# A change to a kernel

A Trainium2 kernel in raw Bass. Each change is traced through the code before it is run; then its result is given, and at the end why.

## The inputs

From the reference program:

~~~python
kernel_name = 'mk_flamingo_gated_d4_seqx_r8_942a25'
~~~

The reference program's inputs, by name, type and shape:

~~~text
x: float32 [32, 128, 128]
ctx_1024: float32 [32, 128, 128]
mask_BxSxS2_if1: int32 [32, 128, 128]
mask_1x1xSxS2_bf1: bool [1, 1, 128, 128]
g_xattn: float32 [4]
g_ffn: float32 [4]
L0_xattn_w_q: float32 [128, 128]
L0_xattn_w_k: float32 [128, 128]
L0_xattn_w_v: float32 [128, 128]
L0_xattn_w_o: float32 [128, 128]
L0_xattn_b_o: float32 [128]
L0_ffn_gate_w: float32 [8, 128]
L0_ffn_gate_bias: float32 [8]
L0_ffn_w1: float32 [8, 128, 128]
L0_ffn_w3: float32 [8, 128, 128]
L0_ffn_w2: float32 [8, 128, 128]
L0_ffn_sw1: float32 [256, 128]
L0_ffn_sw3: float32 [256, 128]
L0_ffn_sw2: float32 [128, 256]
L1_xattn_Wq: float32 [128, 128]
L1_xattn_bq: float32 [128]
L1_xattn_Wk: float32 [128, 128]
L1_xattn_bk: float32 [128]
L1_xattn_Wv: float32 [128, 128]
L1_xattn_bv: float32 [128]
L1_xattn_Wo: float32 [128, 128]
L1_xattn_bo: float32 [128]
L1_ffn_Wq: float32 [16, 64, 128]
L1_ffn_Wk: float32 [16, 64, 128]
L1_ffn_Wv: float32 [8, 64, 128]
L1_ffn_Ws: float32 [16, 8, 128]
L1_ffn_Wd: float32 [16, 8, 128]
L1_ffn_Wo: float32 [8, 128, 64]
L2_xattn_ig_kernel: float32 [384, 4]
L2_xattn_ig_bias: float32 [4]
L2_xattn_fg_kernel: float32 [384, 4]
L2_xattn_fg_bias: float32 [4]
L2_xattn_outnorm_weight: float32 [4, 32]
L2_ffn_w1: float32 [512, 128]
L2_ffn_conv_w: float32 [512, 1, 3]
L2_ffn_conv_b: float32 [512]
L2_ffn_w2: float32 [128, 512]
L3_xattn_Wq: float32 [128, 128]
L3_xattn_bq: float32 [128]
L3_xattn_Wk: float32 [128, 128]
L3_xattn_bk: float32 [128]
L3_xattn_Wv: float32 [128, 128]
L3_xattn_bv: float32 [128]
L3_xattn_Wo: float32 [128, 128]
L3_xattn_bo: float32 [128]
L3_xattn_W1: float32 [128, 512]
L3_xattn_b1: float32 [512]
L3_xattn_W2: float32 [512, 128]
L3_xattn_b2: float32 [128]
L3_xattn_ln1_g: float32 [128]
L3_xattn_ln1_b: float32 [128]
L3_xattn_ln2_g: float32 [128]
L3_xattn_ln2_b: float32 [128]
L3_ffn_gate_w: float32 [16, 128]
L3_ffn_bias_e: float32 [16]
L3_ffn_up_w: float32 [16, 64, 128]
L3_ffn_down_w: float32 [16, 128, 64]
L3_ffn_shared_up: float32 [256, 128]
L3_ffn_shared_down: float32 [128, 256]
~~~

## The kernel

This version passes the check below. Parts that the changes do not touch are left out, as marked.

~~~python
import itertools
from contextlib import ExitStack
import numpy as np
import concourse.bass as bass
from concourse import mybir
F32 = mybir.dt.float32
BF16 = mybir.dt.bfloat16
I32 = mybir.dt.int32
U8 = mybir.dt.uint8
ALU = mybir.AluOpType
ACT = mybir.ActivationFunctionType
AX = mybir.AxisListType
B, S, D = 32, 128, 128
G = 2
LANES = 2
TURNS = B // (G * LANES)
T = G * S
H, DH = 16, 8
HQ = 4
NEG = -1.0e30
LN_EPS = 1e-5
E0, F0 = 8, 2
# ... lines 23 to 26 left out
TG = S // 16
E3, I3 = 16, 64
ROUND = 1.5 * 2.0 ** 23
A0, M0, A1, SW, ML, CF, WA, M3 = range(8)
TURN, SHIFT = 39873, 1339
BEATS_PE = (
# ... lines 33 to 43 left out
BEATS_ACT = (
# ... lines 45 to 51 left out
BEATS_DVE = (
# ... lines 53 to 62 left out
BEATS_POOL = (
    56292, 62108, 65236, 78903, 83359, 84939, 84939, 88197, 90116, 92203, 92980,)
BEATS_SP = (
    -178284, -178284, -178193, -178193, -177326, -177326, -177326, -177009, -177009, -176487, -175517, -168289, -168289,
    -167984, -167955, -167955, -167775, -166618, -166580, -166580, -160674, -145843,)
SPARES = (
# ... lines 69 to 90 left out
class Signal:
    def __init__(self, sems, per):
        self.sems, self.per = sems, per
    def __getitem__(self, k):
        return self.sems[k]
    def n(self, i, j=0):
        return i * self.per + j + 1
class Ticks:
    def __init__(self, sems):
        self.sems, self.n = sems, [0] * len(sems)
    def __getitem__(self, k):
        return self.sems[k]
    def up(self, k):
        self.n[k] += 1
        return self.sems[k]
def weight_columns():
    sizes = dict(
# ... lines 108 to 114 left out
        f1_3=F3, fb1_3=F3 // 128, f2_3=F3, g1_3=128, b1_3=128, g2_3=128, b2_3=128,
        gw3=E3, gb3=E3, up3=10 * 128, down3=10 * 128,
    )
    at, cols = 0, {}
    for name, n in sizes.items():
        cols[name] = (at, n)
        at += n
    return cols, at
COLS, NCOLS = weight_columns()
ROWS_STEPS = 9
BIAS_ROWS = dict(bo0=(0, 0, 128), bv1=(0, 128, 128), bo1=(0, 256, 128), bv3=(0, 384, 128), bo3=(32, 0, 128),
                 fb2_3=(32, 128, 128), convb=(64, 0, F2), gb2=(96, 0, 2 * NH2))
def b3(ap, n=G):
    return ap.rearrange("p (b c) -> p b c", b=n)
def bc(ap, axis, n):
    a = ap.unsqueeze(axis)
    shape = list(a.shape)
    shape[axis] = n
    return a.broadcast_to(shape)
def cols(n, width=128):
    return slice(n * width, (n + 1) * width)
def build(nc, x_in, ctx_in, ctxT_in, mask0_in, mask1_in, w_in, pick_in, out):
    with ExitStack() as ctx:
        def sb(name, cols, dt=F32, parts=128):
            return ctx.enter_context(nc.sbuf_tensor(name, [parts, cols], dt))
        def pair(name, cols, dt=F32):
            return [sb(f"{name}_{k}", cols, dt) for k in range(LANES)]
        def sem(name):
            return ctx.enter_context(nc.semaphore(name))
        def signal(name, per):
            return Signal([sem(f"{name}_{k}") for k in range(LANES)], per)
        s_w0, s_w1, s_w2 = sem("w0_loaded"), sem("w1_loaded"), sem("w2_loaded")
        s_clear, s_setup, s_gates, s_rows = sem("clear"), sem("setup"), sem("gates"), sem("rows")
        s_wsum, s_wtot, s_wscale, s_quant = sem("wsum"), sem("wtot"), sem("wscale"), sem("quant")
        ctx_ld, x_ld, out_st = signal("ctx_ld", 48), signal("x_ld", 16), signal("out_st", 16)
        x_up = signal("x_up", 8)
        ve, pw = signal("ve", 11), signal("pw", 11)
        xn_ok, xnT_ps, xnT_ok = signal("xn_ok", 9), signal("xnT_ps", 12), signal("xnT_ok", 12)
        y_ps = signal("y_ps", 8)
        k_ps, k_ok, v_ps, v_ok, q_ps, q_ok = (signal(n, 3) for n in ("k_ps", "k_ok", "v_ps", "v_ok", "q_ps", "q_ok"))
        s_ps, nm_ok, p_ok = signal("s_ps", 25), signal("nm_ok", 25), signal("p_ok", 25)
        pT_ps, pT_ok, o_ps = signal("pT_ps", 25), signal("pT_ok", 25), signal("o_ps", 25)
        ov_ok, ot_ps, o_ok = signal("ov_ok", 4), signal("ot_ps", 4), signal("o_ok", 5)
        lg_ps, lg_ok, sg_ok = signal("lg_ps", 4), signal("lg_ok", 2), signal("sg_ok", 5)
        ac_ps, th_ok, h_ok = signal("ac_ps", 22), signal("th_ok", 12), signal("h_ok", 20)
        gp_ok, gT_ps, gT_ok = signal("gp_ok", 2), signal("gT_ps", 2), signal("gT_ok", 2)
        wd_ps, hw_ok = signal("wd_ps", 16), signal("hw_ok", 16)
        tile_ps, tile_ok = signal("tile_ps", 22), signal("tile_ok", 22)
        mx_ok, oa_ok = signal("mx_ok", 3), signal("oa_ok", 8)
        mx_st, sc_ld, dx_ok = signal("mx_st", 48), signal("sc_ld", 16), signal("dx_ok", 3)
        pv_st, pv_ld, mc_ld = ([signal(f"{n}{b}", 16) for b in range(G)] for n in ("pv_st", "pv_ld", "mc_ld"))
        vm_ps, vm_ok, ut_ps, ut_ok = (signal(n, 2) for n in ("vm_ps", "vm_ok", "ut_ps", "ut_ok"))
        vm_ld, o_ld = ([signal(f"{n}{b}", 16) for b in range(G)] for n in ("vm_ld", "o_ld"))
        vm_st, o_st = signal("vm_st", 32), signal("o_st", 64)
        dg_ok, a_ps, an_ok, d_ok = signal("dg_ok", 2), signal("a_ps", 3), signal("an_ok", 3), signal("d_ok", 3)
        c_ps, c_ok, cT_ps, cT_ok = signal("c_ps", 2), signal("c_ok", 4), signal("cT_ps", 4), signal("cT_ok", 4)
        h_ps = signal("h_ps", 1)
        vt, at, = Ticks([sem(f"dve_step_{k}") for k in range(LANES)]), Ticks([sem(f"act_step_{k}") for k in range(LANES)])
        banks = [ctx.enter_context(nc.psum_tensor(f"banks{i}", [128, 1024], F32)) for i in range(4)]
        wt = sb("w_sb", NCOLS)
        def w(name, a=0, b=None):
            start, n = COLS[name]
            return wt[:, start + a:start + (n if b is None else b)]
        m1_ld = sb("m1_ld", 128, U8)
        identb, ones, causb = sb("identb", 128, BF16), sb("ones", 128), sb("causb", 128, BF16)
        mb1 = w("rows", 0, 64).bitcast(BF16)
        pickb, rowsb = sb("pickb", 4 * 128, BF16), sb("rowsb", 512, BF16)
        tg = sb("tg", 8)
        half = sb("half", 8)
        bq1s = sb("bq1s", 2)
        wstat = sb("wstat", 8)
        wconv = w("conv")
        w2b = w("cw1", 0, F2 // 2).bitcast(BF16)
        ident = w("ident")
        pick0b = sb("pick0b", E0, BF16)
        pick3b = sb("pick3b", E3 // 2 * 128, BF16)
        qk = pair("qk", 2 * 8 * T)
        gpart = pair("gpart", G * 128, BF16)
        gateT = pair("gateT", T, BF16)
        m_ld, mb0 = pair("m_ld", T, I32), pair("mb0", T, BF16)
        ctxN, ctxT, xn, xnT = (pair(n, T) for n in ("ctxN", "ctxT", "xn", "xnT"))
        x = [pair(f"x{turn}", T) for turn in range(2)]
        va, oa = pair("va", G * H * D1 + D1), pair("oa", G * H * D1)
        va3 = [v[:, :].rearrange("p (n d) -> p n d", d=D1) for v in va]
        gs, gm, gt = (pair(n, G * 256) for n in ("gs", "gm", "gt"))
        tmp, PP = pair("tmp", 1024), pair("PP", 2048)
        P, PT = [p[:, 0:1024] for p in PP], [p[:, 1024:2048] for p in PP]
        mixd, seld = pair("mixd", G * TG * 64), pair("seld", G * 2 * TG * 32)
        pick_ld = tmp[0][:, 0:E3 // 2 * 128]
        mixc, selc = [g[:, 0:256] for g in gt], [g[:, 256:512] for g in gt]
        pv1, pvR = P, [o[:, 1024:2048] for o in oa]
        vr = [(PT[k], tmp[k][:, :]) for k in range(LANES)]
        def scratch(name, *shape):
            return [nc.dram_tensor(f"{name}_{k}", (G, S) + shape, F32).ap() for k in range(LANES)]
        pv_d, mix_d, sel_d, v_d, o_d = (scratch(n, m) for n, m in (("pv_d", 512), ("mix_d", 128), ("sel_d", 128), ("v_d", 1024),
                                                                    ("o_d", 1024)))
        nm = pair("nm", 16)
        st, mv = pair("st", 6 * G), pair("mv", 2 * G)
        sm, tp = pair("sm", 32), pair("tp", 64)
        y_st = [w("cw2", k * T, (k + 1) * T) for k in range(LANES)]
        bkm = sb("bkm", 4)
        nwt = w("nw2")
        oTu = [o[:, 1024:1536] for o in oa]
        qT = [g[:, 0:T] for g in gs]
        oT = xnT
        th = [[t[:, cols(n, T)] for n in range(4)] for t in tmp]
        th2 = [[t[:, cols(n, F2)] for n in range(G)] for t in tmp]
        gw1, gw2 = [o[:, 0:512] for o in oa], [o[:, 512:1024] for o in oa]
        r2 = [v[:, 0:G * F2 // 2].bitcast(BF16) for v in va]
        r2T = [v[:, G * F2 // 2:G * F2].bitcast(BF16) for v in va]
        xqT = [g[:, 0:G * 130].rearrange("p (b t) -> p b t", t=130) for g in gt]
        def bank(k, n):
            return banks[2 * k + n // 2][:, cols(n % 2, 512)]
        def start_bias(pe, acc, name, copies=G):
            row, col, n = BIAS_ROWS[name]
            moving = rowsb[:, col:col + n]
            return pe.matmul(acc, pickb[:, cols(row // 32)], bc(moving, 1, copies) if copies > 1 else moving, start=True,
                             stop=False, skip_group_check=True)
        spares = [itertools.cycle(SPARES) for _ in range(LANES)]
        def spare(pe, k, n, c=0):
            for _ in range(next(spares[k])):
                pe.matmul(bank(k, n)[:, cols(c, T)], identb[:, :], bc(identb[:, :], 1, G), start=True, stop=True,
                          skip_group_check=True)
        def pe_turn(pe, k, i, j, src, n):
            spare(pe, k, n)
            pe.wait_ge(xn_ok[k], xn_ok.n(i, j))
            for b in range(G):
                e = pe.transpose(bank(k, n)[:, cols(b)], src[:, cols(b)], ident)
            e.then_inc(xnT_ps[k], 1)
        def pe_small_attention(pe, k, i, s):
            stage = (A0, A1)[s]
            wq, wk, wv, wo = (w(n + str(s)) for n in ("wq", "wk", "wv", "wo"))
            yield
            spare(pe, k, 3)
            if s == 0:
                pe.wait_ge(ctx_ld[k], 48 * (i + 1))
            if i + s:
                pe.wait_ge(x_up[k], x_up.n(i, stage - 1))
            pe.matmul(bank(k, 0)[:, 0:T], wk, ctxT[k][:, :], start=True, stop=True).then_inc(k_ps[k], 1)
            if s == 1:
                start_bias(pe, bank(k, 1)[:, 0:T], "bv1")
            for b in range(G):
                e = pe.matmul(bank(k, 1)[:, cols(b)], ctxT[k][:, cols(b)], wv, start=s == 0, stop=True, skip_group_check=s == 1)
            e.then_inc(v_ps[k], 1)
            yield
            pe_turn(pe, k, i, (XN_A0, XN_A1)[s], xn[k], 2)
            yield
            spare(pe, k, 3)
            pe.wait_ge(xnT_ok[k], xnT_ok.n(i, (XT_A0, XT_A1)[s]))
            pe.matmul(bank(k, 3)[:, 0:T], wq, xnT[k][:, :], start=True, stop=True).then_inc(q_ps[k], 1)
            km = qk[k][:, 0:G * 512].rearrange("p (b n) -> p b n", b=G)
            v4 = va[k][:, 0:G * H * 32].rearrange("p (b h d) -> p b h d", b=G, h=H)
            mask = [mb0[k][:, cols(b)] if s == 0 else mb1[:, :] for b in range(G)]
            def scores(p):
                b, first = p // 2, 2 * (p % 2)
                if p == 0:
                    spare(pe, k, 2)
                    pe.wait_ge(q_ok[k], q_ok.n(i, s))
                    pe.wait_ge(k_ok[k], k_ok.n(i, s))
                    pe.wait_ge(v_ok[k], v_ok.n(i, s))
                for c in range(2):
                    if p:
                        pe.wait_ge(p_ok[k], p_ok.n(i, 8 * s + 2 * p - 2 + c))
                    pe.matmul(bank(k, c), identb[:, :], bc(mask[b], 1, HQ), start=True, stop=False, skip_group_check=True)
                for c in range(2):
                    rows = cols(first + c, 32)
                    pe.matmul(bank(k, c), qT[k][rows, cols(b)], km[rows, b, :], start=False, stop=True,
                              skip_group_check=True).then_inc(s_ps[k], 1)
            def values(u):
                b, g = divmod(u, 4)
                if u == 4:
                    pe.wait_ge(ov_ok[k], ov_ok.n(i, 2 * s))
                if g < 3:
                    spare(pe, k, 3, 1)
                pe.wait_ge(pT_ok[k], pT_ok.n(i, 8 * s + u))
                for j in range(HQ):
                    e = pe.matmul(bank(k, 3)[32 * j:32 * j + 32, cols(g)], v4[:, b, HQ * g + j, :],
                                  PT[k][:, 512 * (u % 2) + 128 * j:][:, 0:128], start=True, stop=True,
                                  tile_position=(0, 32 * j))
                e.then_inc(o_ps[k], 1)
            def turn_out(b):
                n = 2 * b
                spare(pe, k, n)
                pe.wait_ge(ov_ok[k], ov_ok.n(i, 2 * s + b))
                for g in range(4):
                    e = pe.transpose(bank(k, n)[:, cols(g)], oTu[k][:, cols(g)], ident)
                e.then_inc(ot_ps[k], 1)
            for u in range(10):
                if 1 <= u < 9:
                    yield
                    pe_turn_map(pe, k, i, 8 * s, u - 1)
                if u in (0, 2, 4, 6):
                    yield
                    scores(u // 2)
                if u == 9:
                    yield
                    turn_out(0)
                if u >= 2:
                    yield
                    values(u - 2)
            yield
            turn_out(1)
            yield
            pe.wait_ge(o_ok[k], o_ok.n(i, 2 * s))
            spare(pe, k, 0)
            pe.wait_ge(o_ok[k], o_ok.n(i, 2 * s + 1))
            for b in range(G):
                e = pe.transpose(bank(k, 0)[:, cols(b)], oa[k][:, cols(b)], ident)
            e.then_inc(xnT_ps[k], 1)
            yield
            spare(pe, k, 1)
            if i + s == 0:
                pe.wait_ge(s_rows, ROWS_STEPS)
            start_bias(pe, bank(k, 1)[:, 0:T], ("bo0", "bo1")[s])
            pe.wait_ge(xnT_ok[k], xnT_ok.n(i, (XT_O0, XT_O1)[s]))
            for b in range(G):
                e = pe.matmul(bank(k, 1)[:, cols(b)], oT[k][:, cols(b)], wo, start=False, stop=True, skip_group_check=True)
            e.then_inc(y_ps[k], 1)
        def pe_turn_map(pe, k, i, first, u):
            if u >= 1:
                pe.wait_ge(pT_ok[k], pT_ok.n(i, first + u - 1))
            spare(pe, k, 2)
            pe.wait_ge(p_ok[k], p_ok.n(i, first + u))
            for j in range(HQ):
                e = pe.transpose(bank(k, 2)[:, cols(j)], P[k][:, 512 * (u % 2) + 128 * j:][:, 0:128], ident)
            e.then_inc(pT_ps[k], 1)
        def pe_mixture0(pe, k, i):
            yield
            pe_turn(pe, k, i, XN_M0, xn[k], 0)
            if i == 0 and k == 0:
                pe.wait_ge(s_wsum, 3)
                pe.matmul(bank(k, 3)[:, 0:2], ones[:, :], wstat[:, 2:4], start=True, stop=True).then_inc(s_wtot, 1)
            yield
            spare(pe, k, 2)
            pe.wait_ge(xnT_ok[k], xnT_ok.n(i, XT_M0))
            for b in range(G):
                e = pe.matmul(bank(k, 1)[:, cols(b, E0)], xnT[k][:, cols(b)], w("gw0"), start=True, stop=True)
            e.then_inc(lg_ps[k], 1)
            for n in range(E0 + F0):
                yield
# ... lines 355 to 369 left out
        def pe_turn_gates(pe, k, i, s):
            pe.wait_ge(gp_ok[k], gp_ok.n(i, s))
            bb = bank(k, 2)[:, 0:T // 2].bitcast(BF16)
            for b in range(G):
                e = pe.transpose(bb[:, cols(b)], gpart[k][:, cols(b)], identb[:, :])
            e.then_inc(gT_ps[k], 1)
        def pe_weighed_sum(pe, k, i, s, sel, weight):
            def widen(n):
                if n == 0:
                    spare(pe, k, 1)
                    pe.wait_ge(gT_ok[k], gT_ok.n(i, s))
                if n >= 3:
                    pe.wait_ge(hw_ok[k], hw_ok.n(i, 8 * s + n - 3))
                pe.matmul(bank(k, (1, 3, 2)[n % 3])[:, 0:T], sel[n], gateT[k][:, :], start=True,
                          stop=True).then_inc(wd_ps[k], 1)
            def add(n):
                if n < 8:
                    pe.wait_ge(hw_ok[k], hw_ok.n(i, 8 * s + n))
                for b in range(G):
                    e = pe.matmul(bank(k, 0)[:, cols(b)], qk[k][:, n * T + b * 128:n * T + (b + 1) * 128],
                                  w(weight, n * 128, (n + 1) * 128), start=n == 8 and b == 0, stop=n == 7, skip_group_check=True)
                return e
            yield
            pe.wait_ge(h_ok[k], h_ok.n(i, 10 * s + 9))
# ... lines 394 to 403 left out
        def pe_switched_attention(pe, k, i):
# ... lines 405 to 427 left out
            def scores(p):
# ... lines 429 to 433 left out
                else:
                    pe.wait_ge(p_ok[k], p_ok.n(i, 16 + 2 * p - 1))
                for j in range(HQ):
                    c = (HQ * half + j) * T + b * 128
                    for r in range(2):
                        rows = cols(r, 64)
                        e = pe.matmul(bank(k, r)[:, cols(j)], qA[rows, c:c + 128], kA[rows, c:c + 128],
                                      start=j == 0, stop=True, skip_group_check=True)
                        if j == HQ - 1:
                            e.then_inc(s_ps[k], 1)
            def mix_values(b):
# ... lines 445 to 449 left out
                for g in range(TG):
                    for r in range(4):
                        rows = cols(r, 32)
                        e = pe.matmul(bank(k, 2 + r // 2)[cols(r % 2, 64), cols(g, 64)],
                                      mixd[k][rows, cols(b * TG + g, 64)], pvR[k][rows, cols(b * TG + g, 64)],
                                      start=True, stop=True, skip_group_check=True, tile_position=(32 * r, 64 * (r % 2)))
                e.then_inc(vm_ps[k], 1)
            def values(u):
                b, g = divmod(u, 4)
                if u >= 1:
                    pe.wait_ge(oa_ok[k], oa_ok.n(i, u - 1))
                spare(pe, k, 3)
                pe.wait_ge(pT_ok[k], pT_ok.n(i, 16 + u))
                if g == 0:
                    pe.wait_ge(vm_ld[b][k], 16 * (i + 1))
                for j in range(HQ):
                    n = b * H + 8 * (g // 2) + 2 * j + g % 2
                    e = pe.matmul(bank(k, 3)[:, cols(j)], PT[k][:, 512 * (u % 2) + 128 * j:][:, 0:128],
                                  va3[k][:, n:G * H + 1:G * H - n, :], start=True, stop=True)
                e.then_inc(o_ps[k], 1)
            def mix_outputs(b):
                if b == 0:
# ... lines 472 to 474 left out
                for g in range(TG):
                    for half in range(2):
                        for r in range(2):
                            rows = cols(r, 64)
                            e = pe.matmul(bank(k, r)[cols(half, 64), cols(b * TG + g, 32)],
                                          va[k][rows, cols(b * 16 + half * TG + g, 64)],
                                          seld[k][rows, cols(b * 16 + half * TG + g, 32)],
                                          start=True, stop=True, skip_group_check=True, tile_position=(64 * r, 64 * half))
                e.then_inc(ut_ps[k], 1)
            def project_out(b):
                spare(pe, k, 2, 1)
                pe.wait_ge(ut_ok[k], ut_ok.n(i, b))
                uT = tmp[k][:, cols(b, 512)].rearrange("p (e q) -> p e q", e=E1)
                for n in range(E1):
                    for half in range(2):
                        rows = cols(half, 64)
                        e = pe.matmul(bank(k, 2)[rows, cols(b)], uT[rows, n, :], w("so1", n * 128, (n + 1) * 128)[rows, :],
                                      start=n == 0, stop=n == E1 - 1, skip_group_check=True, tile_position=(64 * half, 64 * half))
                return e
            yield
            scores(0)
# ... lines 496 to 519 left out
        def pe_mlstm(pe, k, i):
            NGK = 2 * NH2
            v4 = va[k][:, 0:G * NH2 * (DH2 + 1)].rearrange("p (b h d) -> p b h d", b=G, h=NH2)
            lg = [bank(k, 1)[:, cols(b, NGK)] for b in range(G)]
            def maps(s):
                for b in range(G):
                    for j in range(2):
                        rows = cols(2 * s + j, 32)
                        e = pe.matmul(bank(k, 2 + j)[:, cols(2 * s + b)], xnT[k][rows, cols(b)], ctxT[k][rows, cols(b)],
                                      start=True, stop=True, skip_group_check=True)
                e.then_inc(c_ps[k], 1)
# ... lines 531 to 549 left out
            for s in range(2):
                yield
                spare(pe, k, s)
                pe.wait_ge(dg_ok[k], dg_ok.n(i, s))
                pe.matmul(bank(k, s), identb[:, :], bc(causb[:, :], 1, HQ), start=True, stop=False, skip_group_check=True)
                pe.matmul(bank(k, s), ones[:, :], tmp[k][:, cols(s, 512)], start=False, stop=True,
                          skip_group_check=True).then_inc(a_ps[k], 1)
            for s in range(2):
# ... lines 558 to 560 left out
                pe.wait_ge(c_ok[k], c_ok.n(i, s))
                for j in range(HQ):
                    e = pe.transpose(bank(k, s)[:, cols(j)], P[k][:, 512 * s + 128 * j:][:, 0:128], ident)
                e.then_inc(cT_ps[k], 1)
            for s in range(2):
# ... lines 566 to 569 left out
                for j in range(2):
                    for b in range(G):
                        n = 2 * j + b
                        e = pe.matmul(bank(k, 2)[:, (4 * s + n) * 33:(4 * s + n + 1) * 33], PT[k][:, 512 * s + 128 * n:][:, 0:128],
                                      v4[:, b, 2 * s + j, :], start=True, stop=True)
            e.then_inc(h_ps[k], 1)
        def pe_conv_ffn(pe, k, i):
# ... lines 577 to 609 left out
        def pe_wide_attention(pe, k, i):
# ... lines 611 to 641 left out
            spare(pe, k, 3)
            pe.wait_ge(pT_ok[k], pT_ok.n(i, 24))
            pe.wait_ge(v_ok[k], v_ok.n(i, 2))
            for b in range(G):
                e = pe.matmul(bank(k, 3)[:, cols(b, 129)], PT[k][:, cols(b)], v3[:, b, :], start=True, stop=True)
            e.then_inc(o_ps[k], 1)
            yield
            spare(pe, k, 1)
# ... lines 650 to 680 left out
        def pe_mixture3(pe, k, i):
# ... lines 682 to 686 left out
            for b in range(G):
                e = pe.matmul(bank(k, 1)[:, cols(b, E3)], xnT[k][:, cols(b)], w("gw3"), start=True, stop=True)
            e.then_inc(lg_ps[k], 1)
            for n in range(10):
# ... lines 691 to 703 left out
        def pe_lane(pe, k):
            for i in range(TURNS):
                yield from pe_small_attention(pe, k, i, 0)
                yield from pe_mixture0(pe, k, i)
                yield from pe_small_attention(pe, k, i, 1)
                yield from pe_switched_attention(pe, k, i)
                yield from pe_mlstm(pe, k, i)
                yield from pe_conv_ffn(pe, k, i)
                yield from pe_wide_attention(pe, k, i)
                yield from pe_mixture3(pe, k, i)
        def act_turned(act, k, i, j, n):
            act.wait_ge(xnT_ps[k], xnT_ps.n(i, j))
            act.activation(xnT[k][:, :], bank(k, n)[:, 0:T], ACT.Copy).then_inc(xnT_ok[k], 1)
        def act_map(act, k, i, n, u, bank_, maps):
            act.wait_ge(nm_ok[k], nm_ok.n(i, n))
            if u >= 2:
                act.wait_ge(pT_ps[k], pT_ps.n(i, n - 2))
            for j in range(maps):
                m = 4 * (u % 4) + j
                e = act.activation(P[k][:, 512 * (u % 2) + 128 * j:][:, 0:128], bank_[:, cols(j)], ACT.Exp, bias=nm[k][:, m:m + 1])
            e.then_inc(p_ok[k], 1)
        def act_map_turned(act, k, i, n, u, maps):
            act.wait_ge(pT_ps[k], pT_ps.n(i, n))
            if u >= 2:
                act.wait_ge(o_ps[k], o_ps.n(i, n - 2))
            act.activation(PT[k][:, 512 * (u % 2):512 * (u % 2) + maps * 128], bank(k, 2)[:, 0:maps * 128],
                           ACT.Copy).then_inc(pT_ok[k], 1)
        def act_small_attention(act, k, i, s):
            stage = (A0, A1)[s]
            yield
            act.wait_ge(k_ps[k], k_ps.n(i, s))
            km = qk[k][:, 0:G * 512].rearrange("p (b j t) -> p b j t", b=G, j=HQ)
            for j in range(HQ):
                e = act.activation(km[:, :, j, :], b3(bank(k, 0)[:, 0:T]), ACT.Identity, scale=w("head4", j, j + 1),
                                   bias=0.0 if s == 0 else bkm[:, j:j + 1])
# ... lines 739 to 745 left out
            def gather_out(b):
                act.wait_ge(o_ps[k], o_ps.n(i, 8 * s + 4 * b + 3))
                act.activation(oTu[k], bank(k, 3), ACT.Copy).then_inc(ov_ok[k], 1)
            for u in range(9):
                if u < 8:
                    yield
                    act_map(act, k, i, 8 * s + u, u, bank(k, u % 2), HQ)
                if u == 5:
                    yield
# ... lines 755 to 776 left out
        def act_gates_turned(act, k, i, s):
            act.wait_ge(gT_ps[k], gT_ps.n(i, s))
            act.activation(gateT[k][:, :], bank(k, 2)[:, 0:T // 2].bitcast(BF16), ACT.Copy).then_inc(gT_ok[k], 1)
        def act_switched_attention(act, k, i):
# ... lines 781 to 798 left out
            def spread(dense, blocks, mask, width):
                d3 = dense.rearrange("p (n c) -> p n c", c=width)
                b3_ = blocks.rearrange("p (n c) -> p n c", c=4 * width)
                for t in range(4):
                    e = act.activation(b3_[:, :, cols(t, width)], d3, ACT.Copy, scale=w(mask, t, t + 1))
                e.then_inc(dx_ok[k], 1)
            def keep_values(b):
                act.wait_ge(vm_ps[k], vm_ps.n(i, b))
                act.activation(vr[k][b].rearrange("p (g f d) -> p f g d", g=TG, f=2),
                               banks[2 * k + 1][:, :].rearrange("p (f g d) -> p f g d", f=2, g=TG), ACT.Copy).then_inc(vm_ok[k], 1)
            def keep_outputs(b):
                act.wait_ge(ut_ps[k], ut_ps.n(i, b))
                for r in range(2):
                    dst = tmp[k][:, cols(b, 512)].rearrange("p (e g r q) -> p g r q e", e=E1, g=TG, r=2)[:, :, r]
                    e = act.activation(dst, bank(k, r)[:, cols(b, 256)].rearrange("p (g q e) -> p g q e", g=TG, e=E1), ACT.Copy)
                e.then_inc(ut_ok[k], 1)
            for b in range(G):
                yield
                act.wait_ge(mc_ld[b][k], 16 * (i + 1))
                spread(mixc[k][:, cols(b)], mixd[k][:, cols(b, TG * 64)], "tok8", H)
                yield
                keep_values(b)
            for p in range(5):
                if p >= 1:
                    yield
                    if p == 1:
                        act.wait_ge(vm_st[k], vm_st.n(i, 15))
                    act_map_turned(act, k, i, 16 + 2 * p - 2, 2 * p - 2, HQ)
                if p < 4:
                    yield
                    if p == 0:
                        act.wait_ge(pv_st[0][k], 16 * (i + 1))
                    act_map(act, k, i, 16 + 2 * p, 2 * p, bank(k, 0), HQ)
                if p >= 1:
                    yield
                    act_map_turned(act, k, i, 16 + 2 * p - 1, 2 * p - 1, HQ)
                if p < 4:
                    yield
                    if p == 0:
                        act.wait_ge(pv_st[1][k], 16 * (i + 1))
                    act_map(act, k, i, 16 + 2 * p + 1, 2 * p + 1, bank(k, 1), HQ)
                if p == 3:
                    yield
# ... lines 842 to 846 left out
        def act_mlstm(act, k, i):
            n = G * NH2
            ab = gs[k][:, 0:n]
            g4 = bank(k, 1)[:, 0:G * 2 * NH2].rearrange("p (b k h) -> p b k h", b=G, k=2)
            v4 = va[k][:, 0:G * NH2 * (DH2 + 1)].rearrange("p (b h d) -> p b h d", b=G, h=NH2)
            yield
            act_turned(act, k, i, XT_ML, 0)
# ... lines 854 to 859 left out
            act.activation(ab, ab, ACT.Ln, bias=1.0).then_inc(sg_ok[k], 1)
            act.activation(v4[:, :, :, 0:DH2].rearrange("p b h d -> p (b h) d"),
                           ctxN[k][:, :].rearrange("p (n d) -> p n d", d=DH2), ACT.Copy)
            for s in range(2):
                yield
                act.wait_ge(an_ok[k], an_ok.n(i, s))
                for j in range(HQ):
                    e = act.activation(P[k][:, 512 * s + 128 * j:][:, 0:128], bank(k, s)[:, cols(j)], ACT.Exp,
                                       bias=nm[k][:, 4 * s + j:4 * s + j + 1])
                e.then_inc(d_ok[k], 1)
            for s in range(2):
                yield
                act.wait_ge(cT_ps[k], cT_ps.n(i, s))
                act.activation(PT[k][:, cols(s, 512)], bank(k, s), ACT.Copy).then_inc(cT_ok[k], 1)
                if s == 0:
                    act.wait_ge(an_ok[k], an_ok.n(i, 2))
# ... lines 876 to 914 left out
        def act_mixture3(act, k, i):
# ... lines 916 to 918 left out
            act.wait_ge(lg_ps[k], lg_ps.n(i, 3))
            act.activation(gs[k][:, 0:G * E3], bank(k, 1)[:, 0:G * E3], ACT.Exp, scale=-1.0).then_inc(sg_ok[k], 1)
            for n in range(10):
                yield
# ... lines 923 to 929 left out
        def act_lane(act, k):
            for i in range(TURNS):
                yield from act_small_attention(act, k, i, 0)
                yield from act_mixture0(act, k, i)
                yield from act_small_attention(act, k, i, 1)
                yield from act_switched_attention(act, k, i)
                yield from act_mlstm(act, k, i)
                yield from act_conv_ffn(act, k, i)
                yield from act_wide_attention(act, k, i)
                yield from act_mixture3(act, k, i)
        def dve_rstd(dve, k, i, j, a, mul, add):
            dve.wait_ge(vt[k], vt.n[k])
            dve.tensor_scalar(a, a, mul, add, ALU.mult, ALU.add).then_inc(ve[k], 1)
            yield
            dve.wait_ge(pw[k], pw.n(i, j))
# ... lines 945 to 975 left out
        def dve_gated_add(dve, k, i, stage, y, n):
            dve.wait_ge(y_ps[k], y_ps.n(i, y))
            layer = stage // 2 + 4 * (stage % 2)
            dve.scalar_tensor_tensor(x[i % 2][k][:, :], bank(k, n)[:, 0:T], tg[:, layer:layer + 1], x[i % 2][k][:, :],
                                     ALU.mult, ALU.add).then_inc(x_up[k], 1)
# ... lines 981 to 1011 left out
            lo, hi = (a[:, 0:n * width].rearrange("p (n e) -> p n e", e=width) for a in (below, above))
            p4 = pairs[:, 0:n * width * width].rearrange("p (n i j) -> p n i j", i=width, j=width)
            p3 = pairs[:, 0:n * width * width].rearrange("p (n c) -> p n c", n=n)
            dve.wait_ge(vt[k], vt.n[k])
            dve.tensor_tensor(p4, bc(src3, 2, width), bc(src3, 3, width), ALU.is_ge).then_inc(vt.up(k), 1)
            dve.wait_ge(vt[k], vt.n[k])
            dve.tensor_tensor(p3, p3, bc(tri, 1, n), ALU.mult).then_inc(vt.up(k), 1)
            yield
            dve.wait_ge(vt[k], vt.n[k])
            dve.tensor_reduce(hi, p4.rearrange("p n i j -> p n j i"), AX.X, ALU.add).then_inc(vt.up(k), 1)
            dve.tensor_reduce(lo, p4, AX.X, ALU.add).then_inc(vt.up(k), 1)
            yield
            dve.wait_ge(vt[k], vt.n[k] - 1)
            dve.tensor_tensor(hi, hi, bc(limit, 1, n), ALU.add).then_inc(vt.up(k), 1)
            dve.wait_ge(vt[k], vt.n[k])
            dve.tensor_tensor(mask3, lo, hi, ALU.is_lt).then_inc(vt.up(k), 1)
            yield
        def dve_max(dve, k, i, n, first, scores, maps, clamp):
            m = nm[k][:, first:first + maps]
            dve.wait_ge(s_ps[k], s_ps.n(i, n))
            e = dve.tensor_reduce(m, b3(scores[:, 0:maps * 128], maps), AX.X, ALU.max, negate=True)
            if clamp:
                e.then_inc(vt.up(k), 1)
                dve.wait_ge(vt[k], vt.n[k])
                e = dve.tensor_scalar(m, m, -NEG / 10, None, ALU.min)
            e.then_inc(nm_ok[k], 1)
        def dve_small_attention(dve, k, i, s):
            stage = (A0, A1)[s]
            ln = dve_layernorm(dve, k, i, (VE_A0, VE_A1)[s], x[i % 2][k], xn[k], xn_ok[k])
            yield
            if s == 0:
                if i == 0 and k == 0:
                    dve.wait_ge(s_gates, 1)
                dve.wait_ge(x_ld[k], 16 * (i + 1))
                dve.wait_ge(ctx_ld[k], 48 * (i + 1))
                if i:
                    dve.wait_ge(x_up[k], x_up.n(i - 1, M3))
                dve.tensor_scalar(mb0[k][:, :], m_ld[k][:, :], 0.0, NEG, ALU.is_equal, ALU.mult)
            else:
                dve.wait_ge(x_up[k], x_up.n(i, stage - 1))
            next(ln)
            v4 = va[k][:, 0:G * H * 32].rearrange("p (b h d) -> p b h d", b=G, h=H)
            if s == 0:
                dve.memset(va[k][:, 0:G * H * 32], 0.0).then_inc(vt.up(k), 1)
                dve.wait_ge(vt[k], vt.n[k])
                dve.memset(v4[:, :, :, DH], 1.0)
            yield
            dve.wait_ge(v_ps[k], v_ps.n(i, s))
            dve.tensor_copy(v4[:, :, :, 0:DH].rearrange("p b h d -> p (b h) d"),
                            bank(k, 1)[:, 0:T].rearrange("p (n d) -> p n d", d=DH)).then_inc(v_ok[k], 1)
            yield
            next(ln, None)
            late = dve_constants(dve) if i + k + s == 0 else iter(())
            for u in range(8):
                yield
                dve_max(dve, k, i, 8 * s + u, 4 * (u % 4), bank(k, u % 2), HQ, s == 0)
                if u % 2:
                    for n in (u - 1, u):
                        yield
                        dve.wait_ge(pT_ps[k], pT_ps.n(i, 8 * s + n))
                        if n >= 2:
                            dve.wait_ge(o_ps[k], o_ps.n(i, 8 * s + n - 2))
                        dve.tensor_copy(PT[k][:, cols(n % 2, 512)], bank(k, 2)).then_inc(pT_ok[k], 1)
                next(late, None)
            yield
            dve_small_out(dve, k, i, s, 0)
            yield
            dve_small_out(dve, k, i, s, 1)
            yield
            dve_gated_add(dve, k, i, stage, (Y_A0, Y_A1)[s], 1)
        def dve_small_out(dve, k, i, s, b):
            rec = sm[k][:, cols(b, H)]
            o3 = bank(k, 2 * b).rearrange("p (h d) -> p h d", h=H)
            dve.wait_ge(ot_ps[k], ot_ps.n(i, 2 * s + b))
            dve.reciprocal(rec, o3[:, :, DH]).then_inc(vt.up(k), 1)
            dve.wait_ge(vt[k], vt.n[k])
            dve.tensor_tensor(oa[k][:, cols(b)].rearrange("p (h d) -> p h d", h=H), o3[:, :, 0:DH], bc(rec, 2, DH),
                              ALU.mult).then_inc(o_ok[k], 1)
        def dve_mixture0(dve, k, i):
            ne = G * E0
            sc, sel = gs[k][:, 0:ne], gs[k][:, ne:2 * ne]
            sc3, sel3 = b3(sc), b3(sel)
            mx = sm[k][:, 0:G]
            yield
            dve.wait_ge(x_up[k], x_up.n(i, A0))
            ln = dve_layernorm(dve, k, i, VE_M0, x[i % 2][k], xn[k], xn_ok[k])
            next(ln)
            if i == 0 and k == 0:
                dve_weight_sums(dve)
            yield
            next(ln, None)
            def hidden(n):
                a, c = (bank(k, (2, 3, 0, 1)[n % 4])[:, cols(m, T)] for m in range(2))
                tn = th[k][n % 4][:, 0:T]
                dve.wait_ge(th_ok[k], th_ok.n(i, n))
                dve.scalar_tensor_tensor(tn, tn, 1.0, a, ALU.add, ALU.mult).then_inc(vt.up(k), 1)
                dve.wait_ge(vt[k], vt.n[k])
                dve.scalar_tensor_tensor(qk[k][:, cols(n, T)], tn, 0.5 if n >= E0 else 1.0, c, ALU.mult,
                                         ALU.mult).then_inc(h_ok[k], 1)
            def gates():
                l3 = b3(bank(k, 1)[:, 0:ne])
                dve.wait_ge(lg_ps[k], lg_ps.n(i, 0))
                dve.tensor_reduce(mx, l3, AX.X, ALU.max).then_inc(vt.up(k), 1)
                dve.wait_ge(vt[k], vt.n[k])
                dve.tensor_tensor(sc3, l3, bc(mx, 2, E0), ALU.subtract).then_inc(lg_ok[k], 1)
                yield
                dve.wait_ge(sg_ok[k], sg_ok.n(i, 0))
                dve.tensor_reduce(mx, sc3, AX.X, ALU.add).then_inc(vt.up(k), 1)
                dve.wait_ge(vt[k], vt.n[k])
                dve.reciprocal(mx, mx).then_inc(vt.up(k), 1)
                yield
                dve.wait_ge(vt[k], vt.n[k])
                dve.tensor_tensor(sc3, sc3, bc(mx, 2, E0), ALU.mult).then_inc(vt.up(k), 1)
                dve.wait_ge(vt[k], vt.n[k])
                dve.tensor_tensor(sel3, sc3, bc(w("gb0"), 1, G), ALU.add).then_inc(vt.up(k), 1)
                yield from dve_rank(dve, k, sel, E0, gm[k][:, 0:ne], gw1[k], gw2[k], gw2[k][:, 16:], w("tri8"), w("lim8"))
                dve.wait_ge(vt[k], vt.n[k])
                dve.scalar_tensor_tensor(sc, sc, 0.5, gm[k][:, 0:ne], ALU.mult, ALU.mult).then_inc(vt.up(k), 1)
                yield from dve_split_gates(dve, k, sc, E0)
            g = gates()
            yield
            next(g)
            if i == 0 and k == 0:
# ... lines 1135 to 1160 left out
        def dve_weigh(dve, k, i, s, n):
            h = qk[k][:, cols(n, T)]
            dve.wait_ge(wd_ps[k], wd_ps.n(i, 8 * s + n))
            if s == 1:
                dve.wait_ge(h_ok[k], h_ok.n(i, 10 + n))
            dve.tensor_tensor(h, h, bank(k, (1, 3, 2)[n % 3])[:, 0:T], ALU.mult).then_inc(hw_ok[k], 1)
        def dve_switched_attention(dve, k, i):
# ... lines 1168 to 1190 left out
            def chosen():
                yield from dve_top(dve, k, gs[k][:, 256:512], E1, 2, gm[k][:, 256:512], seld[k][:, 0:256], seld[k][:, 256:512],
                                   w("rev8"))
                dve.wait_ge(vt[k], vt.n[k])
                dve.memset(tp[k][:, 63:64], 0.0).then_inc(mx_ok[k], 1)
            c = chosen()
            def divide(u):
                b, g = divmod(u, 4)
                o4 = bank(k, 3).rearrange("p (h s d) -> p h s d", h=HQ, s=2)
                rec = sm[k][:, cols(u % 4, HQ)]
                dst = oa[k][:, :].rearrange("p (b g j r d) -> p b g j r d", b=G, g=2, j=HQ, r=2)[:, b, g // 2, :, g % 2, :]
                dve.wait_ge(o_ps[k], o_ps.n(i, 16 + u))
                dve.reciprocal(rec, o4[:, :, 1, 0]).then_inc(vt.up(k), 1)
                dve.wait_ge(vt[k], vt.n[k])
                dve.tensor_tensor(dst, o4[:, :, 0, :], bc(rec, 2, D1), ALU.mult).then_inc(oa_ok[k], 1)
            for p in range(5):
                if p < 4:
                    for r in range(2):
                        yield
                        dve_max(dve, k, i, 16 + 2 * p + r, 4 * (2 * p + r) % 16, bank(k, r), HQ, False)
                if p >= 1:
                    yield
# ... lines 1213 to 1221 left out
        def dve_mlstm(dve, k, i):
# ... lines 1223 to 1226 left out
            h3 = hn.rearrange("p (n d) -> p n d", d=DH2)
            v4 = va[k][:, 0:G * NH2 * (DH2 + 1)].rearrange("p (b h d) -> p b h d", b=G, h=NH2)
            least, norm, vr, mn = (sm[k][:, cols(m, n)] for m in (0, 1, 3, 2))
            yield
            dve.wait_ge(x_up[k], x_up.n(i, SW))
            ln = dve_layernorm(dve, k, i, VE_ML, x[i % 2][k], xn[k], xn_ok[k])
            next(ln)
            dve.memset(v4[:, :, :, DH2], 1.0)
            yield
            next(ln, None)
# ... lines 1237 to 1249 left out
            for s in range(2):
                yield
                dve.tensor_tensor(tmp[k][:, cols(s, 512)].rearrange("p (h b t) -> p h b t", h=2, b=G),
                                  bc(bc(ident, 1, G), 1, 2), bc(av3.rearrange("p b h -> p h b")[:, 2 * s:2 * s + 2, :], 3, 128),
                                  ALU.mult).then_inc(dg_ok[k], 1)
            for s in range(2):
                yield
                dve.wait_ge(a_ps[k], a_ps.n(i, 1 + s))
                dve.tensor_reduce(nm[k][:, 4 * s:4 * s + 4], b3(bank(k, s), HQ), AX.X, ALU.max, negate=True).then_inc(an_ok[k], 1)
            dve.wait_ge(an_ok[k], an_ok.n(i, 1))
            dve.tensor_tensor(least.rearrange("p (h b) -> p h b", b=G), nm[k][:, 0:n].rearrange("p (h b) -> p h b", b=G),
                              cum.rearrange("p (b h) -> p h b", b=G), ALU.subtract).then_inc(an_ok[k], 1)
            for s in range(2):
# ... lines 1263 to 1266 left out
                dve.scalar_tensor_tensor(Pd, banks[2 * k + 1][:, :].rearrange("p (j s c) -> p j s c", j=2, s=2)[:, :, s, :], DH2 ** -0.5, Pd, ALU.mult, ALU.mult).then_inc(c_ok[k], 1)
            sq = tmp[k][:, 512:512 + T]
            o3 = bank(k, 2)[:, 0:n * 33].rearrange("p (n d) -> p n d", d=33)
            total = o3[:, :, DH2]
# ... lines 1271 to 1353 left out
        def dve_wide_attention(dve, k, i):
# ... lines 1355 to 1373 left out
            rec = sm[k][:, 0:G]
            dve.wait_ge(o_ps[k], o_ps.n(i, 24))
            dve.reciprocal(rec, o3[:, :, D]).then_inc(vt.up(k), 1)
            dve.wait_ge(vt[k], vt.n[k])
# ... lines 1378 to 1391 left out
        def dve_mixture3(dve, k, i):
            ne, ng = G * E3, G * 4
            sc, sel, mk, pr, w1_, w2_, gmk = (gs[k][:, cols(m, ne)] for m in range(7))
            sc3, sel3, g4 = b3(sc), b3(sel), sel.rearrange("p (g e) -> p g e", e=4)
# ... lines 1396 to 1409 left out
            def routing():
# ... lines 1411 to 1417 left out
                dve.tensor_tensor(g4, g4, bc(gmk[:, 0:ng], 2, 4), ALU.mult).then_inc(vt.up(k), 1)
                yield from dve_rank(dve, k, sel, E3, mk, gw1[k], w1_, w2_, w("tri16"), w("lim16"))
                dve.wait_ge(vt[k], vt.n[k])
                dve.tensor_tensor(sc, sc, mk, ALU.mult).then_inc(vt.up(k), 1)
# ... lines 1422 to 1430 left out
                dve.wait_ge(vt[k], vt.n[k])
                dve.tensor_tensor(sc3, sc3, bc(tot, 2, E3), ALU.mult).then_inc(vt.up(k), 1)
                yield from dve_split_gates(dve, k, sc, E3)
            r = routing()
            for n in range(14):
# ... lines 1436 to 1447 left out
        def dve_setup(dve):
            dve.memset(ones[:, :], 1.0)
            dve.memset(pickb[:, :], 0.0).then_inc(s_clear, 1)
            dve.wait_ge(s_clear, 1)
            for n in range(4):
                dve.memset(pickb[cols(n, 32), cols(n)], 1.0)
            dve.memset(half[:, :], -0.5)
            for k in range(LANES):
                dve.memset(gpart[k][:, :], 0.0)
                dve.memset(va3[k][:, G * H, :], 1.0)
            dve.wait_ge(s_w0, 16)
            dve.tensor_copy(identb[:, :], ident).then_inc(s_setup, 1)
        def dve_constants(dve):
            part = mixd[0][:, 0:256].bitcast(BF16)
            rest = w("rows")
            dve.wait_ge(s_w1, 48)
# ... lines 1464 to 1479 left out
            yield
            dve.tensor_copy(pick3b[:, :], pick_ld)
            dve.tensor_copy(pick0b[:, :], w("pick0"))
            yield
            dve.tensor_scalar(mb1[:, :], m1_ld[:, :], 0.0, NEG, ALU.is_equal, ALU.mult)
            dve.tensor_scalar(bq1s[:, 0:1], w("bq1"), DH ** -0.5, None, ALU.mult)
            for j in range(HQ):
                e = dve.tensor_tensor(bkm[:, j:j + 1], w("bk1"), w("head4", j, j + 1), ALU.mult)
            e.then_inc(s_rows, 1)
        def dve_weight_sums(dve):
            dve.wait_ge(s_w2, 16)
            dve.tensor_scalar(bq1s[:, 1:2], w("bq3"), D ** -0.5, None, ALU.mult)
            dve.tensor_scalar(nwt[:, :], w("nw2"), tg[:, 2:3], -DH2 ** 0.5, ALU.mult, ALU.mult)
            dve.tensor_tensor(w("gk2", 2 * NH2, 4 * NH2), w("gk2", 2 * NH2, 4 * NH2), w("gk2", 4 * NH2, 6 * NH2),
                              ALU.add).then_inc(s_wsum, 1)
            for n, name in enumerate(("cw1", "cw2")):
                dve.tensor_reduce(wstat[:, 2 + n:3 + n], w(name), AX.X, ALU.add, apply_absolute_value=True).then_inc(s_wsum, 1)
# ... lines 1497 to 1516 left out
        def dve_lane(dve, k):
            for i in range(TURNS):
                yield from dve_small_attention(dve, k, i, 0)
                yield from dve_mixture0(dve, k, i)
                yield from dve_small_attention(dve, k, i, 1)
                yield from dve_switched_attention(dve, k, i)
                yield from dve_mlstm(dve, k, i)
                yield from dve_conv_ffn(dve, k, i)
                yield from dve_wide_attention(dve, k, i)
                yield from dve_mixture3(dve, k, i)
        def pool_lane(pool, k):
            for i in range(TURNS):
                for j in range(11):
                    yield
                    if j == VE_HN:
                        a = sm[k][:, 24:24 + G * NH2]
                    else:
                        a = mv[k][:, :].rearrange("p (b c) -> p b c", c=2)[:, :, 1]
                    n = a.shape[-1]
                    pool.wait_ge(ve[k], ve.n(i, j))
                    pool.tensor_tensor(a, a, half[:, 0:n], ALU.pow).then_inc(pw[k], 1)
        block = ctx.enter_context(nc.Block())
        @block.tensor
        def _(pe):
            pe.wait_ge(s_setup, 1)
            weave(BEATS_PE, (pe_lane(pe, 0), pe_lane(pe, 1)))
        @block.scalar
        def _(act):
            act.wait_ge(s_w0, 16)
            act.activation(tg[:, :], w("gates"), ACT.Tanh).then_inc(s_gates, 1)
            weave(BEATS_ACT, (act_lane(act, 0), act_lane(act, 1)))
        @block.vector
        def _(dve):
            dve_setup(dve)
            weave(BEATS_DVE, (dve_lane(dve, 0), dve_lane(dve, 1)))
        @block.gpsimd
        def _(pool):
            weave(BEATS_POOL, (pool_lane(pool, 0), pool_lane(pool, 1)))
        @block.sync
        def _(sp):
            def load_ctx(k, i):
                n = (i * LANES + k) * G
                for dst, src in ((ctxN[k], ctx_in), (m_ld[k], mask0_in)):
                    sp.dma_start(b3(dst[:, :]), src[n:n + G, :, :].rearrange("b t c -> t b c")).then_inc(ctx_ld[k], 16)
                sp.dma_start(ctxT[k][:, :], ctxT_in[:, n * S:(n + G) * S]).then_inc(ctx_ld[k], 16)
            def load_x(k, i):
                n = (i * LANES + k) * G
                sp.dma_start(b3(x[i % 2][k][:, :]), x_in[n:n + G, :, :].rearrange("b t c -> t b c")).then_inc(x_ld[k], 16)
            def sp_lane(k):
                for i in range(TURNS):
# ... lines 1567 to 1612 left out
                    sp.wait_ge(x_up[k], x_up.n(i, M3))
                    n = (i * LANES + k) * G
                    sp.dma_start(out[n:n + G, :, :].rearrange("b t c -> t b c"), b3(y_st[k])).then_inc(out_st[k], 16)
            small, first = COLS["causal"][0], COLS["sq1"][0]
# ... lines 1617 to 1620 left out
            load_ctx(1, 0)
            sp.dma_start(pick_ld, pick_in).then_inc(s_w1, 16)
            sp.dma_start(m1_ld[:, :], mask1_in).then_inc(s_w1, 16)
            sp.dma_start(wt[:, small:first], w_in[:, small:first]).then_inc(s_w1, 16)
            sp.dma_start(wt[:, first:NCOLS], w_in[:, first:NCOLS]).then_inc(s_w2, 16)
            weave(BEATS_SP, (sp_lane(0), sp_lane(1)))
            for k in range(LANES):
                sp.wait_ge(out_st[k], 16 * TURNS)
def pack_weights(v):
    def row(a):
        return np.broadcast_to(np.asarray(a).reshape(1, -1), (128, np.asarray(a).size))
    def col(a):
        a = np.asarray(a)
        return a.reshape(-1, 128).T
    def tiles(a):
        a = np.asarray(a)
        return a.reshape(-1, 128, a.shape[1]).transpose(1, 0, 2).reshape(128, -1)
    p = np.arange(128)
    f = {k: np.asarray(a) for k, a in v.items()}
    parts = dict(
# ... lines 1641 to 1662 left out
        so1=np.tile(f["L1_ffn_Wo"].transpose(2, 0, 1).reshape(D1, -1), (2, 1)),
# ... lines 1664 to 1683 left out
    for name, (r, c, n) in BIAS_ROWS.items():
        at = COLS["rows"][0] + c
        packed[r:r + 3, at:at + n] = rows[name]
    return packed
def kernel(**inputs):
    import concourse.bacc as bacc
# ... lines 1690 to 1692 left out
    arrays = {
# ... lines 1694 to 1699 left out
        "pick": np.pad(np.tile(np.repeat(np.eye(E3, dtype=np.float32), 64, axis=1), (3, 1)), ((0, 128 - 3 * E3), (0, 0))),
    }
    arrays = {k: np.ascontiguousarray(a) for k, a in arrays.items()}
    args = [nc.dram_tensor(k, a.shape, mybir.dt.from_np(a.dtype), kind="ExternalInput").ap() for k, a in arrays.items()]
    out = nc.dram_tensor("out", (B, S, D), F32, kind="ExternalOutput").ap()
    build(nc, *args, out)
    r = run_bass_kernel_spmd(nc, [arrays], core_ids=[0])
    return r.results[0]["out"]
~~~

## The check

Each version is built for the chip and then run in the instruction-level simulator with its race detector on. The run must end, and the outputs must be finite and agree with the reference within bounds. A version can fail by a data race, a semaphore race, a deadlock, NaN or inf, wrong values, a read of memory that it has not written, or a refusal by the build. The simulator fills memory that was never written with NaN and refuses most reads of bytes that still belong to an earlier tile. The race detector takes semaphore waits and drains, with what follows from them, as order. Queue order serves between TensorE's matmuls and transposes, except in the row-tile case below; on another engine it does not order a compute instruction's write after an earlier compute instruction's read, whatever the distance. It also counts as data races, when nothing orders them, two engines on one PSUM bank and 32-partition quadrant, reads included; two matmuls from different row tiles of one tiling mode into one bank and quadrant; and two Pool instructions in which different Q7 cores both read or both write the same 16 partitions, the cores being counted from each operand's start partition. A wait on an engine's compute instruction covers its earlier compute instructions. Most reads of SBUF or PSUM bytes last written under another tensor's name are refused, padding included.

## Change 1, to the kernel above

~~~diff
--- before.py
+++ after.py
@@ -199,8 +199,9 @@
         gs, gm, gt = (pair(n, G * 256) for n in ("gs", "gm", "gt"))
         tmp, PP = pair("tmp", 1024), pair("PP", 2048)
         P, PT = [p[:, 0:1024] for p in PP], [p[:, 1024:2048] for p in PP]
+        PT4 = [[PT[k][:, 0:512], PT[k][:, 512:1024], tmp[k][:, 0:512], tmp[k][:, 512:1024]] for k in range(LANES)]
         mixd, seld = pair("mixd", G * TG * 64), pair("seld", G * 2 * TG * 32)
-        pick_ld = tmp[0][:, 0:E3 // 2 * 128]
+        pick_ld = mixd[1][:, 0:E3 // 2 * 128]
         mixc, selc = [g[:, 0:256] for g in gt], [g[:, 256:512] for g in gt]
         pv1, pvR = P, [o[:, 1024:2048] for o in oa]
         vr = [(PT[k], tmp[k][:, :]) for k in range(LANES)]
@@ -282,16 +283,20 @@
                               skip_group_check=True).then_inc(s_ps[k], 1)
             def values(u):
                 b, g = divmod(u, 4)
-                if u == 4:
+                if g == 0:
+                    spare(pe, k, 3, 1)
+                if g % 2 == 0:
+                    return
+                if u == 5:
                     pe.wait_ge(ov_ok[k], ov_ok.n(i, 2 * s))
-                if g < 3:
+                if g == 1:
                     spare(pe, k, 3, 1)
                 pe.wait_ge(pT_ok[k], pT_ok.n(i, 8 * s + u))
-                for j in range(HQ):
-                    e = pe.matmul(bank(k, 3)[32 * j:32 * j + 32, cols(g)], v4[:, b, HQ * g + j, :],
-                                  PT[k][:, 512 * (u % 2) + 128 * j:][:, 0:128], start=True, stop=True,
-                                  tile_position=(0, 32 * j))
-                e.then_inc(o_ps[k], 1)
+                for n in (u - 1, u):
+                    for j in range(HQ):
+                        e = pe.matmul(bank(k, 3)[32 * j:32 * j + 32, cols(n % 4)], v4[:, b, HQ * (n % 4) + j, :],
+                                      PT4[k][n % 4][:, cols(j)], start=True, stop=True, tile_position=(0, 32 * j))
+                    e.then_inc(o_ps[k], 1)
             def turn_out(b):
                 n = 2 * b
                 spare(pe, k, n)
@@ -1069,9 +1074,9 @@
                     for n in (u - 1, u):
                         yield
                         dve.wait_ge(pT_ps[k], pT_ps.n(i, 8 * s + n))
-                        if n >= 2:
-                            dve.wait_ge(o_ps[k], o_ps.n(i, 8 * s + n - 2))
-                        dve.tensor_copy(PT[k][:, cols(n % 2, 512)], bank(k, 2)).then_inc(pT_ok[k], 1)
+                        if n >= 4:
+                            dve.wait_ge(o_ps[k], o_ps.n(i, 8 * s + n - 4))
+                        dve.tensor_copy(PT4[k][n % 4], bank(k, 2)).then_inc(pT_ok[k], 1)
                 next(late, None)
             yield
             dve_small_out(dve, k, i, s, 0)
~~~

### Trace

1. The hunks, in order.
 - a) `PT4` is new. Slots 0 and 1 are the halves of `PT[k]`, and slots 2 and 3 are the halves of `tmp[k]` (512 fp32 columns each).
 - b) `pick_ld` moves from `tmp[0]` to `mixd[1]`, 1024 columns.
 - c) `values(u)` in `pe_small_attention` works in pairs. Even `g` returns early, with a spare only at `g == 0`. The `ov_ok` wait moves from `u == 4` to `u == 5`. Odd `u` issues eight matmuls into bank 3 and two `o_ps` increments.
 - d) The DVE copy of turned maps goes to `PT4[k][n % 4]`, and its wait becomes `o_ps` of `n - 4` for `n >= 4`.

2. Size and legality of a) and b). `mixd` has `G * TG * 64` = 2·8·64 = 1024 columns, and `pick_ld` needs `E3 // 2 * 128` = 8·128 = 1024, so it fits. No SBUF is added. Each `PT4` entry is 512 fp32 columns in SBUF, a legal DVE output and a legal moving operand; `cols(j)` gives 128 columns of it.

3. `pick_ld` in `mixd[1]`: could lane 1's `spread` overwrite it before `dve.tensor_copy(pick3b[:, :], pick_ld)` reads it? The copy sits in `dve_constants`, before the final `e.then_inc(s_rows, 1)`. PE in each lane does `pe.wait_ge(s_rows, ROWS_STEPS)` at turn 0 before the first `y_ps`. Lane 1's later stages follow from that `y_ps` through `x_up`, so its spread in the switched attention comes after the read. DMA writes and DVE reads use the one name `mixd`. `part` is in `mixd[0]`, a different tensor. Some constant lines are left out; nothing printed conflicts.

4. `tmp[k]` as slots 2 and 3: is anything there still live? On lane 0 at turn 0, `pick_ld` would have been, and it has moved. Turn i, s=0: DVE waits `x_up.n(i - 1, M3)`, which follows the last hidden work in `tmp`, and the wait covers DVE's earlier reads. At s=1, `x_up.n(i, stage - 1)` follows mixture 0. After the attention, ACT writes `th` only following PE's `y_ps`, DVE's `x_up` and the next `xn_ok`, so the value reads are done. `vr[k][1]` is written after `vm_ps` of a later stage. The printed lines close it.

5. Slot reuse inside one attention, s=0. Copies 0 to 3 fill slots 0 to 3 with no `o_ps` wait. Copy 4 rewrites slot 0 and waits for `o_ps` of 0, which `values(1)` gives. Copy 5 waits for map 1, copy 6 for map 2 and copy 7 for map 3, the last two given by `values(3)`. Each wait names the matmuls that read the slot being replaced.

6. Can these waits form a cycle? PE's order by loop index is:
 - 3: turn_map(2), values(1)
 - 4: turn_map(3), scores(2), values(2)
 - 5: turn_map(4), values(3)
 - 6: turn_map(5), scores(3), values(4)
 - 7: turn_map(6), values(5)
 - 8: turn_map(7), values(6)
 - 9: turn_out(0), values(7)

 Copy 4 needs values(1), issued before turn_map(4); copy 6 needs values(3), issued before turn_map(6). values(5) needs `ov_ok` from `gather_out(0)`, which needs only `o_ps` of 3 from values(3). ACT's exact line for that call is left out, but the placement after map 5 suits the order. No cycle appears.

7. `o_ps` counts: each odd `u` adds two, so eight per attention, as before. A DVE or ACT wait for map 3 is met only by the second increment of `values(3)`. Semaphore use is unchanged in kind.

8. Bank 3 and the spares. `spare(pe, k, 3, 1)` writes `bank(k, 3)[:, cols(1, T)]`. T = 256, so the columns are 256:512, on all 128 partitions: output groups 2 and 3.
 - At u=0, `scores(0)` has already waited `q_ok`, so the q result in bank 3 is consumed.
 - At u=1 the spare precedes the writes to groups 0 and 1, and groups 2 and 3 are not yet produced.
 - At u=5 it follows the `ov_ok` wait.
 - At u=4, `g == 0`, so the spare runs and the function returns. The old code did `pe.wait_ge(ov_ok[k], ov_ok.n(i, 2 * s))` at u=4 before its spare; that wait is now met only at u=5.

9. Does another wait put `gather_out(0)` before the u=4 spare? `gather_out(0)` is `act.activation(oTu[k], bank(k, 3), ACT.Copy)` after `o_ps` of 3, reading the whole bank. Between `values(3)` and this spare the lane's own PE code waits for `pT_ok` of 4 and `p_ok` of 5 (turn_map(5)), then `p_ok` of 4 and 5 (scores(3)). On ACT `act_map(5)` precedes the block `if u == 5: yield`, whose body is left out. `p_ok` of 5 is raised before anything in that block, so it cannot cover the gather. `p_ok` of 6 would come too late: PE meets it only in turn_map(6). `pT_ok` of 4 comes from DVE copy 4, which waits `pT_ps` of 4 and `o_ps` of 0, neither tied to the gather. Nothing printed orders the read before the write.

10. Is the spare real? `for _ in range(next(spares[k]))` takes its count from `SPARES`, whose lines are left out; a zero issues no matmul. The attention now calls spare in `values` four times (u = 0, 1, 4, 5) where it called six (u = 0, 1, 2, 4, 5, 6), so the cycle position drifts from one attention to the next. With 8 turns, 2 lanes and 2 attentions there are 32 visits to the u=4 spare, and a nonzero count at one that no other wait puts behind the gather is enough. The spare multiplies with `start=True`, so it replaces groups 2 and 3 of batch 0. The Trainium skill's PSUM page says a TensorE write and a ScalarE read on one bank and quadrant at once collide, so even disjoint columns would not excuse it.

11. Weighing. The `tmp` slots, the moved pick data, the counts and the deadlock question all close. The open place is the bank 3 spare at u=4, issued ahead of the `ov_ok` wait while ACT may still be copying that bank. A race detector going by semaphore order reports it when the count there is nonzero and no wait orders the copy before the spare, whatever the timing; wrong values would be the secondary effect. The remaining doubt is the unseen spare counts. The forecast is a data race on PSUM bank 3 between a PE spare matmul and ACT's `gather_out(0)`.

Verdict before the run: it fails with a data race (chance of passing: 14 in 100).

### Result

The version failed with a data race.

~~~text
PsumBankConflict: PSUM bank conflict (core 0): PE WRITE(banks3) and the earlier Activation READ(banks3) both use PSUM bank 7, partitions 0-31, and nothing orders them: the earlier instruction is Activation instruction #1560 and engine PE is only synchronized with Activation instructions through #1559.
Prior Instruction I-18366 : ACT Activation wait:S[o_ps_1]>=87 out=[dt.float32@oa_1_set+1024:[[2048, 128], [1, 512]]] in=[dt.float32@banks3_set+512:[[1024, 128], [1, 512]], 0, 1, 0] func=ActivationFunctionType.Copy  update:S[ov_ok_1]++1
Current Instruction I-6658 :  PE Matmult out=[dt.float32@banks3_set+768:[[1024, 128], [1, 256]]] in=[dt.bfloat16@identb_set:[[128, 128], [0, 2], [1, 128]], dt.bfloat16@identb_set:[[128, 128], [1, 128]]] start_tensor_calc=True stop_tensor_calc=True tile_size=(128, 128) tile_position=(0, 0) 
~~~

## Trying a fix

Steps 8 and 9 found this: PE's write at banks3+768 is lane 1's `u == 4` spare; Activation #1560, waiting `o_ps_1` >= 87, is turn 3, s=1's `gather_out(0)`, and PE knows only #1559. The `ov_ok` wait must precede that spare; moving it keeps pairing and spares.

~~~diff
--- before.py
+++ after.py
@@ -284,10 +284,10 @@
             def values(u):
                 b, g = divmod(u, 4)
+                if u == 4:
+                    pe.wait_ge(ov_ok[k], ov_ok.n(i, 2 * s))
                 if g == 0:
                     spare(pe, k, 3, 1)
                 if g % 2 == 0:
                     return
-                if u == 5:
-                    pe.wait_ge(ov_ok[k], ov_ok.n(i, 2 * s))
                 if g == 1:
                     spare(pe, k, 3, 1)
~~~

The wait at `u == 4` orders the whole bank read before the spare, and the later `u == 5` spare and matmuls follow it in PE's queue. The gather needs only map 3's `o_ps`, already issued by `values(3)`, and the original kernel waited at this same place, so a deadlock is unlikely. No count or space changes. The remaining risk is a use of `tmp` or `mixd` in left-out lines or later stages. Chance of passing: 88 in 100.

The patched version passed the check.

The patched version passed: PE now has gather_out(0) behind it before the spare at u = 4, in the simulator; it was not run on a chip. The patch cures the fault. Waiting there again holds that spare, and the PE work queued behind it, until the gather is done; pairing, the four slots, the moved `pick_ld` and the spares stay. The hunks were run together, so none is proven alone.

## Why change 1 failed

The rule is the check's own: two engines on one PSUM bank and 32-partition quadrant are a data race unless semaphore waits or drains, with what follows from them, order them, reads included. Before the change `values(u)` met the `ov_ok` wait at `u == 4`, ahead of the spare.

A chip can be harmed too. The spare has `start=True` and can overwrite groups 2 and 3 before ACT copies them. The Trainium skill's PSUM page also says a TensorE write and a ScalarE read on one bank and quadrant at once raise an error. How often timing would expose it was not measured.

The trace in hindsight. Step 9 decided it: it listed the lane's own PE waits between `values(3)` and the u = 4 spare and found none that covers the gather.

The result settles two doubts. A spare count at u = 4 is nonzero (step 10, with `SPARES` left out), and the gather is not covered by any wait PE has made (step 9, where the ACT block after map 5 is left out). Step 4's order for the `th` writes and step 3's for `dve_constants` rested partly on left-out lines, so step 4's "The printed lines close it" claimed too much; the patched version keeps both the `tmp` slots and the moved `pick_ld`, and the check accepts them. The trace named no second fault, and the patched run showed none.

To carry over. When a wait is moved later, check every write left ahead of its new place, filler matmuls included: if it writes a PSUM bank and quadrant that another engine is reading, something must still order that read before it.
